# A change to a kernel

A Trainium2 kernel in raw Bass. Each change is traced through the code before it is run; then its result is given, and at the end why.

## The inputs

From the reference program:

~~~python
kernel_name = 'mk_perceiver_d2_seqx_r8_e969d4'
~~~

The reference program's inputs, by name, type and shape:

~~~text
x: float32 [16, 64, 256]
ctx_512: float32 [16, 128, 64]
L0_xattn_Wq: float32 [2048, 256]
L0_xattn_w_kc_q: float32 [16, 128, 192]
L0_xattn_w_kc_kv: float32 [16, 128, 64]
L0_xattn_W_qr: float32 [16, 192, 64]
L0_xattn_W_kr: float32 [16, 64, 64]
L0_xattn_Wo: float32 [256, 2048]
L0_attn_Wq: float32 [256, 256]
L0_attn_Wk: float32 [256, 256]
L0_attn_Wv: float32 [256, 256]
L0_attn_Wo: float32 [256, 256]
L0_ffn_SU_ug: float32 [256]
L0_ffn_SU_dp: float32 [1024]
L0_ffn_Wscale_ug: float32 [2048]
L0_ffn_Wscale_dp: float32 [256]
L0_ffn_W_up: float32 [1024, 256]
L0_ffn_W_gate: float32 [1024, 256]
L0_ffn_W_down: float32 [256, 1024]
L1_xattn_Wq: float32 [256, 256]
L1_xattn_Wkv_expand: float32 [512, 64]
L1_xattn_Wout: float32 [256, 256]
L1_attn_W_qkv: float32 [8192, 256]
L1_attn_W_z: float32 [4096, 256]
L1_attn_W_a: float32 [32, 256]
L1_attn_W_b: float32 [32, 256]
L1_attn_conv_w: float32 [8192, 4]
L1_attn_A_log: float32 [32]
L1_attn_dt_bias: float32 [32]
L1_attn_norm_w: float32 [128]
L1_attn_W_out: float32 [256, 4096]
L1_ffn_gate_w: float32 [32, 256]
L1_ffn_Wg: float32 [32, 96, 256]
L1_ffn_Wu: float32 [32, 96, 256]
L1_ffn_Wd: float32 [32, 256, 96]
~~~

## The kernel

This version passes the check below. Parts that the changes do not touch are left out, as marked.

~~~python
import numpy as np
import concourse.bass as bass
from concourse import mybir
from contextlib import ExitStack
F32 = mybir.dt.float32
ALU = mybir.AluOpType
ACT = mybir.ActivationFunctionType
AX = mybir.AxisListType
P = 128
B, S, D = 16, 64, 256
TILES = B * S // P
DC = D // P
L, DCTX = 128, 64
H0, K0, CQ, R0 = 16, 128, 192, 64
HQ = CQ // 2
NH, HD = 16, 16
PAIRS = NH // 2
INTER = 1024
IC = INTER // P
HK, HV, DK = 16, 32, 128
NE, TOPK, EI = 32, 8, 96
MC = NE * EI // P
MB = NE * EI // 512
SUB = 16
BIG = 1e30
def shape_constants():
    cols, at = [], {}
    def put(name, a):
        a = np.asarray(a, np.float32)
        full = np.zeros((P, a.shape[1]), np.float32)
        full[:a.shape[0]] = a
        at[name] = (sum(c.shape[1] for c in cols), a.shape[1])
        cols.append(full)
    def rope(length, dim):
        inv = (np.float32(1.0) / np.float32(10000.0) ** (np.arange(0, dim, 2, dtype=np.float32) / np.float32(dim))).astype(np.float32)
        f = np.arange(length, dtype=np.float32)[:, None] * inv[None, :]
        return np.repeat(np.sin(f), 2, axis=-1), np.repeat(np.cos(f), 2, axis=-1)
    i, j = np.arange(P)[:, None], np.arange(P)[None, :]
    t, s = np.arange(P)[:, None] % S, np.arange(S)[None, :]
    put("ident", i == j)
    put("after", (i > j) & (i // S == j // S))
    had = np.array([[(-1.0) ** bin(a & b).count("1") for b in range(P)] for a in range(P)])
    put("had", had)
    put("nhad", -had)
    put("tril", t >= s)
    put("upper", t <= s)
    put("eye16", np.tile(np.eye(SUB).reshape(1, -1), (P, 1)))
    put("neg", np.where(t >= s, 0.0, -BIG))
    put("eye", t == s)
    put("rows", np.concatenate([t // SUB == 1, t // SUB == 3, t // (2 * SUB) == 1], axis=1))
    put("head", np.arange(P)[:, None] // HD == np.arange(P // HD)[None, :])
# ... lines 52 to 59 stand in the diff
    put("sink", sk)
    put("coskT", ck.T)
    put("sinkT", sk.T)
    return np.concatenate(cols, axis=1), at
CONSTS, CONST_AT = shape_constants()
def build(nc, d, out):
    root = ExitStack()
    with root:
        def sb(ctx, name, shape):
            return ctx.enter_context(nc.sbuf_tensor(name, shape, F32))
        def semaphores(ctx, names, phase=""):
            made = {n: nc.alloc_semaphore(phase + n) for n in names.split()}
            def retire():
                nc.clear_and_free_semaphores(list(made.values()))
                nc.all_engine_barrier()
            ctx.callback(retire)
            return made
        X = sb(root, "X", [P, TILES, D])
        con = sb(root, "con", [P, CONSTS.shape[1]])
        HT = sb(root, "HT", [P, DC, B * S])
        bn = sb(root, "bn", [P, 4, 6])
        mv = sb(root, "mv", [P, 4, 2])
        ve = sb(root, "ve", [P, 4, 1])
        rstd = sb(root, "rstd", [P, 4, 1])
        hn = sb(root, "hn", [P, 4, D])
        carrier = sb(root, "carrier", [P, 1])
        PS = root.enter_context(nc.psum_tensor("PS", [P, 8, 512], F32))
        def C(name, rows=P):
            o, n = CONST_AT[name]
            return con[0:rows, o:o + n]
        def over(ap, n):
            return ap.unsqueeze(1).broadcast_to([ap.shape[0], n, ap.shape[1]])
        def each(ap, n):
            return ap.unsqueeze(2).broadcast_to([ap.shape[0], ap.shape[1], n])
        def norm_stats(v, i, p, stats, n):
            v.bn_stats(bn[:, p, :], X[:, bass.ds(i * 2 + p, 1), :]).then_inc(stats, 1)
            v.wait_ge(stats, n * 4 + 1)
            v.memset(carrier[:, :], 0.0)
            v.bn_aggr(mv[:, p, :], bn[:, p, :]).then_inc(stats, 1)
            v.wait_ge(stats, n * 4 + 2)
            v.tensor_scalar(ve[:, p, :], mv[:, p, 1:2], 1e-5, None, ALU.add).then_inc(stats, 1)
        def norm_root(g, n, p, stats, rooted):
            g.wait_ge(stats, n * 4 + 3)
            g.tensor_tensor(rstd[:, p, :], ve[:, p, :], C("mhalf")[:, 0:1], ALU.pow).then_inc(rooted, 1)
        def norm_apply(v, i, p, stats, rooted, turned, n):
            v.wait_ge(turned, n + 1)
            v.wait_ge(rooted, n + 1)
            v.tensor_scalar(hn[:, p, :], X[:, bass.ds(i * 2 + p, 1), :], mv[:, p, 0:1], rstd[:, p, :],
                            ALU.subtract, ALU.mult).then_inc(stats, 1)
        def norm_turn(pe, n, p, bank, stats, turned):
            pe.wait_ge(stats, n * 4 + 4)
            for c in range(DC):
                mm = pe.transpose(PS[:, bank, c * P:(c + 1) * P], hn[:, p, c * P:(c + 1) * P], C("ident"))
            mm.then_inc(turned, 1)
        def hT_psum(bank):
            return PS[:, bank, 0:D].rearrange("p (c n) -> p c n", c=DC)
        mid = root.enter_context(ExitStack())
        kvr = sb(mid, "kvr", [P, B, DCTX])
        kvT = sb(mid, "kvT", [DCTX, B, L])
# ... lines 119 to 325 stand in the diff
        phase4(nc, d, sb, semaphores, C, over, each, X, PS, carrier, norm_stats, norm_root, norm_apply, norm_turn, hT_psum)
        with ExitStack() as ctx:
            s = semaphores(ctx, "stored")
            with nc.Block() as block:
                @block.sync
# ... lines 331 to 336 stand in the diff
                "out res stats root turned hT fh fhs ug th fy")
    with ExitStack() as ctx:
        aw, xw, xkv, ug, dn, wsd, su, sud = weights
        b1 = sb(ctx, "b1", [P, SLOTS, 2048])
        b2 = sb(ctx, "b2", [P, SLOTS, 2048])
        hT = sb(ctx, "hT", [P, SLOTS, DC, P])
        qT = sb(ctx, "qT", [P, SLOTS, DC, P])
        oT = sb(ctx, "oT", [P, SLOTS, DC, P])
        vb = sb(ctx, "vb", [P, SLOTS, 2 * PAIRS, 2, HD])
        mx = sb(ctx, "mx", [P, SLOTS, 16])
        rs = sb(ctx, "rs", [P, SLOTS, 16])
        s = semaphores(ctx, "f_prep f_scale f_pe f_act vzero "
                       + " ".join(f"{n}{p}" for n in PER_SLOT.split() for p in range(SLOTS)), "p2_")
        def at(t):
            return t % SLOTS, t // SLOTS
        def queries(p, b):
            return b1[0:DCTX, p, b * 1024:(b + 1) * 1024].rearrange("p (g n) -> p g n", n=P)
# ... lines 354 to 357 left out
        def ctxT(p):
            return b2[:, p, 0:1024].rearrange("p (g n) -> p g n", n=P)
        def keys(p, c, b):
            o = (c * 2 + b) * 512
            return b1[:, p, o:o + 512]
# ... lines 363 to 373 left out
        with nc.Block() as block:
            @block.sync
            def _(sp):
                def load(t):
                    p, n = at(t)
                    if n:
                        sp.wait_ge(s[f"sc{p}"], n * 4)
                    sp.dma_start(b1[0:DCTX, p, :], TTd[:, 2 * t:2 * t + 2, :, :].rearrange("p b h s -> p (b h s)")).then_inc(s[f"tt{p}"], 16)
                load(0); load(1); load(2); load(3); load(4); load(5); load(6); load(7)
            @block.tensor
            def _(pe):
# ... lines 385 to 388 left out
                def score_x(t, b):
                    p, n = at(t)
                    if b == 0:
                        pe.wait_ge(s[f"tt{p}"], n * 16 + 16)
                        if n:
                            pe.wait_ge(s[f"hT{p}"], n * 4)
# ... lines 395 to 412 left out
                def context(t):
                    p, n = at(t)
                    pe.wait_ge(s[f"pt{p}"], n * 4 + 2)
                    for b in range(2):
# ... lines 417 to 419 left out
                        mm.then_inc(s[f"cx{p}"], 1)
# ... lines 421 to 426 left out
                def turn(t, q):
                    p, n = at(t)
                    pe.wait_ge(s[f"stats{p}"], (n * 4 + q) * 4 + 4)
                    for c in range(DC):
                        mm = pe.transpose(PS[:, 2 * p + TURN_BANK[q], c * P:(c + 1) * P], hn[:, p, c * P:(c + 1) * P], C("ident"))
                    mm.then_inc(s[f"turned{p}"], 1)
                def project(t, a):
                    p, n = at(t)
                    wq = aw[:, :, 0:D] if a == 0 else xw[:, :, 0:D]
                    pe.wait_ge(s[f"hT{p}"], n * 4 + 2 * a + 1)
# ... lines 437 to 487 left out
                def hadamard(t):
                    p, n = at(t)
                    pe.wait_ge(s[f"hT{p}"], n * 4 + 2)
# ... lines 491 to 495 left out
                def up_gate(t, b):
# ... lines 497 to 507 left out
                    mm.then_inc(s[f"ug{p}"], 1)
# ... lines 509 to 544 left out
            def _(a):
                def keep_fold():
                    a.wait_ge(s["f_pe"], 1)
                    a.activation(b2[:, 2, :], PS[:, 4:8, :].rearrange("p k n -> p (k n)"), ACT.Copy).then_inc(s["f_act"], 1)
# ... lines 549 to 562 left out
                def keep_hT(t, q):
# ... lines 564 to 628 left out
            def _(g):
# ... lines 630 to 644 left out
                def root(t, q):
                    p, n = at(t)
                    g.wait_ge(s[f"stats{p}"], (n * 4 + q) * 4 + 3)
                    g.tensor_tensor(rstd[:, p, :], ve[:, p, :], C("mhalf")[:, 0:1], ALU.pow).then_inc(s[f"root{p}"], 1)
# ... lines 649 to 658 left out
            def _(v):
# ... lines 660 to 770 left out
def phase3(nc, d, sb, semaphores, C, over, each, X, HT, PS, carrier):
    TK = B * S
    with ExitStack() as ctx:
        ga = sb(ctx, "ga", [P, TILES, 2 * HV])
        with ExitStack() as c2:
# ... lines 776 to 783 left out
            with nc.Block() as block:
                @block.sync
                def _(sp):
                    sp.dma_start(wab[:, :, :], d["gdn_ab"]).then_inc(s["ab_in"], 16)
                    sp.dma_start(al[:, :], d["gdn_al"].partition_broadcast(P)).then_inc(s["ab_in"], 16)
                    sp.dma_start(dtb[:, :], d["gdn_dt"].partition_broadcast(P)).then_inc(s["ab_in"], 16)
                @block.tensor
                def _(pe):
                    pe.wait_ge(s["ab_in"], 48)
                    for n in range(TILES):
                        for k in range(DC):
                            mm = pe.matmul(PS[:, 0, n * 2 * HV:(n + 1) * 2 * HV], HT[:, k, n * P:(n + 1) * P], wab[:, k, :],
                                           start=(k == 0), stop=(k == DC - 1))
                    mm.then_inc(s["ab_mm"], 1)
                @block.vector
                def _(v):
# ... lines 800 to 815 left out
                def _(a):
                    a.wait_ge(s["ab_v"], 2)
                    a.activation(eb, bv, ACT.Exp).then_inc(s["ab_a"], 1)
                    a.activation(al[:, :], al[:, :], ACT.Exp).then_inc(s["ab_a"], 1)
                    a.activation(ea, av, ACT.Abs).then_inc(s["ab_a"], 1)
                    a.wait_ge(s["ab_a"], 3)
                    a.activation(ea, ea, ACT.Exp, scale=-1.0).then_inc(s["ab_a"], 1)
                    a.wait_ge(s["ab_a"], 4)
                    a.activation(ea, ea, ACT.Ln, bias=1.0).then_inc(s["ab_a"], 1)
        KW = DC * 2 * DK
# ... lines 826 to 829 left out
        wk = sb(ctx, "wkq", [P, KW])
# ... lines 831 to 858 left out
        T = sb(ctx, "T", [P, 2, TILES, S])
        TT16 = sb(ctx, "TT16", [P, 2, TILES, S])
        TT = sb(ctx, "TT", [P, 2, TILES, S])
# ... lines 862 to 865 left out
        ms = sb(ctx, "ms", [P, 2, TILES])
# ... lines 867 to 893 left out
        with nc.Block() as block:
            @block.sync
            def _(sp):
# ... lines 897 to 973 left out
            def _(pe):
# ... lines 975 to 1085 left out
                def grow(j, k):
# ... lines 1087 to 1092 left out
                    for m in range(2 * TILES):
                        for b in range(2):
                            r = slice(64 * b, 64 * b + S)
                            turned = TT16 if k == 4 else TT
# ... lines 1097 to 1194 left out
            def _(a):
# ... lines 1196 to 1308 left out
            def _(g):
# ... lines 1310 to 1326 left out
                    g.tensor_tensor(rr[:, par, :], nm[:, :], C("mhalf")[:, 0:2 * TILES], ALU.pow).then_inc(s["rr"], 1)
# ... lines 1328 to 1387 left out
            def _(v):
# ... lines 1389 to 1445 left out
                def sum_o(hv):
                    v.tensor_reduce(ms[:, hv, :], so[:, hv, :].rearrange("p (n c) -> p n c", c=DK), AX.X, ALU.add).then_inc(s["ms"], 1)
# ... lines 1448 to 1450 left out
                def gates(j):
# ... lines 1452 to 1461 left out
                    v.wait_ge(s["ms"], j * 4 + 2)
                    v.tensor_tensor(ms[:, :, :], ms[:, :, :], over(r2[:, j % 2, TILES:2 * TILES], 2), ALU.mult).then_inc(s["ms"], 1)
                    v.wait_ge(s["ms"], j * 4 + 3)
                    v.tensor_scalar(ms[:, :, :], ms[:, :, :], 1.0 / (4 * DK * DK), 1e-6, ALU.mult, ALU.add).then_inc(s["ms"], 1)
# ... lines 1466 to 1517 left out
def phase4(nc, d, sb, semaphores, C, over, each, X, PS, carrier, norm_stats, norm_root, norm_apply, norm_turn, hT_psum):
    W = NE * EI
    with ExitStack() as ctx:
        wr = sb(ctx, "w_router", [P, DC, NE])
# ... lines 1522 to 1524 left out
        hT = sb(ctx, "hT4", [P, 2, DC, P])
# ... lines 1526 to 1534 left out
        s = semaphores(ctx, "wsm wdn " + "".join(f"wup{m} " for m in range(MB)) + " ".join(f"{n}{p}" for n in names.split() for p in range(2)), "p4_")
        with nc.Block() as block:
            @block.sync
            def _(sp):
                sp.dma_start(wr[:, :, :], d["moe_gate"]).then_inc(s["wsm"], 16)
                for m in range(MB):
                    b = slice(m * 512, (m + 1) * 512)
                    sp.dma_start(wg[:, :, b], d["moe_g"][:, :, b]).then_inc(s[f"wup{m}"], 16)
                    sp.dma_start(wu[:, :, b], d["moe_u"][:, :, b]).then_inc(s[f"wup{m}"], 16)
                sp.dma_start(wd[:, :, :], d["moe_d"]).then_inc(s["wdn"], 16)
            @block.tensor
            def _(pe):
                for p in range(2):
                    pe.sem_inc(s[f"turned{p}"], 1)
                pe.wait_ge(s["wsm"], 16)
                with pe.Fori(0, TILES // 2) as i:
# ... lines 1551 to 1553 left out
                    for p in range(2):
                        pe.wait_ge(s[f"hT{p}"], i + 1)
# ... lines 1556 to 1569 left out
                    for p in range(2):
# ... lines 1571 to 1584 left out
                        mm.then_inc(s[f"dn{p}"], 1)
            @block.scalar
            def _(a):
                for p in range(2):
                    a.sem_inc(s[f"aT{p}"], 2)
                with a.Fori(0, TILES // 2) as i:
                    for p in range(2):
                        a.wait_ge(s[f"turned{p}"], i + 2)
                        a.activation(hT[:, p, :, :], hT_psum(4 * p), ACT.Copy).then_inc(s[f"hT{p}"], 1)
# ... lines 1594 to 1600 left out
                    for p in range(2):
                        for m in range(MB):
                            a.wait_ge(s[f"ht{p}"], i * MB + m + 1)
                            a.activation(acT[:, p, m * 512:(m + 1) * 512], PS[:, 4 * p + m % 2, :], ACT.Copy).then_inc(s[f"aT{p}"], 1)
            @block.gpsimd
            def _(g):
                with g.Fori(0, TILES // 2) as i:
                    for p in range(2):
                        norm_root(g, i, p, s[f"stats{p}"], s[f"root{p}"])
            @block.vector
            def _(v):
                for p in range(2):
                    v.sem_inc(s[f"res{p}"], 1)
                    v.sem_inc(s[f"y{p}"], 4)
                with v.Fori(0, TILES // 2) as i:
# ... lines 1616 to 1619 left out
                    for p in range(2):
                        rt = s[f"rt{p}"]
                        v.wait_ge(s[f"lgt{p}"], i + 1)
                        v.tensor_reduce(lm[:, p, :], PS[:, 4 * p + 3, 0:NE], AX.X, ALU.max).then_inc(rt, 1)
                        v.wait_ge(rt, i * 6 + 1)
                        v.tensor_scalar(lg[:, p, :], PS[:, 4 * p + 3, 0:NE], lm[:, p, :], None, ALU.subtract).then_inc(rt, 1)
                    for p in range(2):
# ... lines 1627 to 1633 left out
                        v.tensor_reduce(lm[:, p, :], top[:, p, :], AX.X, ALU.add).then_inc(rt, 1)
# ... lines 1635 to 1640 left out
                    for p in range(2):
                        yy = s[f"y{p}"]
                        y0 = i * (2 * MB + 1) + 4
                        for m in range(MB):
                            out = act[:, p, m * 512:(m + 1) * 512]
                            v.wait_ge(s[f"th{p}"], i * MB + m + 1)
                            v.scalar_tensor_tensor(out, th[:, p, m % 2, :], 1.0, PS[:, 4 * p + 2 * (m % 2), :], ALU.add, ALU.mult).then_inc(yy, 1)
                            v.wait_ge(yy, y0 + 2 * m + 1)
                            v.tensor_tensor(out, out, PS[:, 4 * p + 2 * (m % 2) + 1, :], ALU.mult).then_inc(yy, 1)
                        v.wait_ge(yy, y0 + 2 * MB)
                        x = act[:, p, :].rearrange("p (e i) -> p e i", i=EI)
                        v.tensor_tensor(x, x, each(rw[:, p, :], EI), ALU.mult).then_inc(yy, 1)
                    for p in range(2):
                        v.wait_ge(s[f"dn{p}"], i + 1)
                        t = bass.ds(i * 2 + p, 1)
                        v.tensor_tensor(X[:, t, :], X[:, t, :], PS[:, 4 * p + 2, 0:D].unsqueeze(1), ALU.add).then_inc(s[f"res{p}"], 1)
def layouts(i):
    def T(a):
        return np.ascontiguousarray(a)
    g = {k: np.asarray(v) for k, v in i.items()}
    n = {"consts": CONSTS, "x": g["x"]}
    ctx = g["ctx_512"]
# ... lines 1663 to 1671 stand in the diff
    n["xattn_w"] = np.concatenate([chunks(T(g["L1_xattn_Wq"].T)), chunks(T(g["L1_xattn_Wout"].T))], axis=2)
    n["xattn_kv"] = T(g["L1_xattn_Wkv_expand"].T)
    n["ffn_ug"] = chunks(T(np.concatenate([g["L0_ffn_W_up"], g["L0_ffn_W_gate"]], axis=0).T))
    n["ffn_ws"] = g["L0_ffn_Wscale_ug"].reshape(1, -1)
    n["ffn_dn"] = chunks(T(g["L0_ffn_W_down"].T))
    n["ffn_wsd"] = g["L0_ffn_Wscale_dp"].reshape(1, -1)
    n["ffn_su"] = T(g["L0_ffn_SU_ug"].reshape(DC, P).T)
    n["ffn_sud"] = T(g["L0_ffn_SU_dp"].reshape(IC, P).T)
    wqkv = chunks(T(g["L1_attn_W_qkv"].T))
    wz = chunks(T(g["L1_attn_W_z"].T))
    cw = g["L1_attn_conv_w"].reshape(-1, P, 4)
    wo = chunks(T(g["L1_attn_W_out"].T))
    packs = []
# ... lines 1685 to 1712 left out
~~~

## The check

Each version is built for the chip and then run in the instruction-level simulator with its race detector on. The run must end, and the outputs must be finite and agree with the reference within bounds. A version can fail by a data race, a semaphore race, a deadlock, NaN or inf, wrong values, a read of memory that it has not written, or a refusal by the build. The simulator fills memory that was never written with NaN and refuses most reads of bytes that still belong to an earlier tile.

## Change 1, to the kernel above

~~~diff
--- before.py
+++ after.py
@@ -52,8 +52,10 @@
     put("mhalf", np.full((P, 32), -0.5))
     put("ones", np.ones((P, 1)))
     sq, cq = rope(S, CQ)
-    put("cosq", np.concatenate([cq[:, :HQ].T, cq[:, HQ:].T], axis=1))
-    put("sinq", np.concatenate([sq[:, :HQ].T, sq[:, HQ:].T], axis=1))
+    c0, c1, s0, s1 = cq[:, :HQ].T, cq[:, HQ:].T, sq[:, :HQ].T, sq[:, HQ:].T
+    k = HQ - 64
+    put("cosq", np.concatenate([np.concatenate([x, x[:k]]) for x in (c0, c1)] + [np.concatenate([c0[k:], c1[k:]])], axis=1))
+    put("sinq", np.concatenate([np.concatenate([x, x[:k]]) for x in (s0, s1)] + [np.concatenate([-s0[k:], s1[k:]])], axis=1))
     sk, ck = rope(L, DCTX)
     sk = sk * np.where(np.arange(DCTX) < DCTX // 2, -1.0, 1.0)
     put("cosk", ck)
@@ -119,207 +121,11 @@
         ctT = sb(mid, "ctT", [DCTX, TILES, 2, S])
         TTd = nc.dram_tensor("queries_scratch", (DCTX, B, H0, S), F32, kind="Internal").ap()
         W2 = sb(mid, "W2", [P, H0 // 2, D])
-        with ExitStack() as ctx:
-            cxT = sb(ctx, "cxT", [DCTX, B, L])
-            cxr = sb(ctx, "cxr", [DCTX, B, L])
-            cx = sb(ctx, "cx", [P, B, DCTX])
-            cr = sb(ctx, "cr", [P, B, DCTX])
-            s = semaphores(ctx, "p0_in p0_ct p0_x p0_kv p0_dve p0_stats0 p0_stats1 p0_root0 p0_root1 p0_turned0 p0_turned1 p0_hT0 p0_hT1")
-            with nc.Block() as block:
-                @block.sync
-                def _(sp):
-                    sp.dma_start(con[:, :], d["consts"]).then_inc(s["p0_x"], 16)
-                    sp.dma_start(X[:, :, :], d["x"].rearrange("(n b) s c -> (b s) n c", b=2)).then_inc(s["p0_x"], 16)
-                    sp.dma_start(cxT[:, :, :], d["ctxT"]).then_inc(s["p0_in"], 16)
-                    sp.dma_start(cxr[:, :, :], d["ctxT_rolled"]).then_inc(s["p0_in"], 16)
-                    sp.dma_start(cx[:, :, :], d["ctx"]).then_inc(s["p0_in"], 16)
-                    sp.dma_start(cr[:, :, :], d["ctx_rolled"]).then_inc(s["p0_in"], 16)
-                    sp.dma_start(ctT[:, :, :, :].rearrange("p t b s -> p (t b) s"), d["ctxT"][:, :, 0:S]).then_inc(s["p0_ct"], 16)
-                    sp.wait_ge(s["p0_ct"], 16)
-                @block.vector
-                def _(v):
-                    v.wait_ge(s["p0_x"], 32)
-                    with v.Fori(0, TILES // 2) as i:
-                        for p in range(2):
-                            norm_stats(v, i, p, s[f"p0_stats{p}"], i)
-                        for p in range(2):
-                            norm_apply(v, i, p, s[f"p0_stats{p}"], s[f"p0_root{p}"], s[f"p0_turned{p}"], i)
-                    v.wait_ge(s["p0_in"], 64)
-                    v.tensor_tensor(kvT[:, :, :], cxT[:, :, :], over(C("coskT", DCTX), B), ALU.mult).then_inc(s["p0_dve"], 1)
-                    v.tensor_tensor(cxr[:, :, :], cxr[:, :, :], over(C("sinkT", DCTX), B), ALU.mult).then_inc(s["p0_dve"], 1)
-                    v.tensor_tensor(kvr[:, :, :], cx[:, :, :], over(C("cosk"), B), ALU.mult).then_inc(s["p0_dve"], 1)
-                    v.tensor_tensor(cr[:, :, :], cr[:, :, :], over(C("sink"), B), ALU.mult).then_inc(s["p0_dve"], 1)
-                    v.wait_ge(s["p0_dve"], 2)
-                    v.tensor_tensor(kvT[:, :, :], kvT[:, :, :], cxr[:, :, :], ALU.add).then_inc(s["p0_kv"], 1)
-                    v.wait_ge(s["p0_dve"], 4)
-                    v.tensor_tensor(kvr[:, :, :], kvr[:, :, :], cr[:, :, :], ALU.add).then_inc(s["p0_kv"], 1)
-                @block.gpsimd
-                def _(g):
-                    g.wait_ge(s["p0_x"], 32)
-                    with g.Fori(0, TILES // 2) as i:
-                        for p in range(2):
-                            norm_root(g, i, p, s[f"p0_stats{p}"], s[f"p0_root{p}"])
-                @block.tensor
-                def _(pe):
-                    for p in range(2):
-                        pe.sem_inc(s[f"p0_turned{p}"], 1)
-                    with pe.Fori(0, TILES // 2) as i:
-                        for p in range(2):
-                            pe.wait_ge(s[f"p0_hT{p}"], i + 1)
-                            norm_turn(pe, i, p, p, s[f"p0_stats{p}"], s[f"p0_turned{p}"])
-                @block.scalar
-                def _(a):
-                    for p in range(2):
-                        a.sem_inc(s[f"p0_hT{p}"], 1)
-                    with a.Fori(0, TILES // 2) as i:
-                        for p in range(2):
-                            a.wait_ge(s[f"p0_turned{p}"], i + 2)
-                            a.activation(HT[:, :, bass.ds(i * 2 * P + p * P, P)], hT_psum(p), ACT.Copy).then_inc(s[f"p0_hT{p}"], 1)
         weights = (aw, xw, xkv, ug, dn, wsd, su, sud) = tuple(
             sb(mid, name, shape) for name, shape in
             (("aw", [P, DC, 4 * D]), ("xw", [P, DC, 2 * D]), ("xkv", [DCTX, 2 * D]), ("ug", [P, DC, 2 * INTER]), ("dn", [P, IC, D]),
              ("wsd", [P, D]), ("su", [P, DC]), ("sud", [P, IC])))
-        KW = D + CQ + DCTX + D
-        RW = CQ + DCTX
-        with ExitStack() as ctx:
-            wk = sb(ctx, "wk", [P, 2, KW])
-            wsu = sb(ctx, "wsu", [P, 2 * INTER])
-            tts = sb(ctx, "tts", [DCTX, 2, 512])
-            wr = sb(ctx, "wr", [R0, 2, RW])
-            cw = sb(ctx, "cw", [P, 2, DC, CQ])
-            mw = sb(ctx, "mw", [HQ, 2, 2, DCTX])
-            ra = sb(ctx, "ra", [HQ, 2, 512])
-            rb = sb(ctx, "rb", [HQ, 2, 512])
-            rc = sb(ctx, "rc", [HQ, 2, 512])
-            rd = sb(ctx, "rd", [HQ, 2, 512])
-            r0 = sb(ctx, "r0", [HQ, 2, 512])
-            r1 = sb(ctx, "r1", [HQ, 2, 512])
-            s = semaphores(ctx, "p1_w0 p1_w1 p1_c p1_mw p1_w2 p1_cs p1_ms p1_w2s p1_q0 p1_q1 p1_prod0 p1_prod1 p1_rope0 p1_rope1 p1_t0 p1_t1 p1_ts0 p1_ts1 p1_st0 p1_st1 p1_next p1_ug")
-            with nc.Block() as block:
-                @block.sync
-                def _(sp):
-                    def load(h, p):
-                        sp.dma_start(wk[:, p, :], d["l0x_k"][bass.ds(h, 1), :, :].rearrange("a p n -> (a p) n")).then_inc(s[f"p1_w{p}"], 16)
-                        sp.dma_start(wr[:, p, :], d["l0x_r"][bass.ds(h, 1), :, :].rearrange("a p n -> (a p) n")).then_inc(s[f"p1_w{p}"], 16)
-                    for p in range(2):
-                        load(p, p)
-                        sp.sem_inc(s[f"p1_st{p}"], 16)
-                    sp.dma_start(dn[:, :, :], d["ffn_dn"]).then_inc(s["p1_next"], 16)
-                    sp.dma_start(wsu[:, :], d["ffn_ws"].partition_broadcast(P)).then_inc(s["p1_ug"], 16)
-                    sp.dma_start(ug[:, :, :], d["ffn_ug"]).then_inc(s["p1_ug"], 16)
-                    sp.dma_start(wsd[:, :], d["ffn_wsd"].partition_broadcast(P)).then_inc(s["p1_next"], 16)
-                    sp.dma_start(su[:, :], d["ffn_su"]).then_inc(s["p1_next"], 16)
-                    sp.dma_start(sud[:, :], d["ffn_sud"]).then_inc(s["p1_next"], 16)
-                    sp.dma_start(aw[:, :, :], d["attn_w"]).then_inc(s["p1_next"], 16)
-                    sp.dma_start(xw[:, :, :], d["xattn_w"]).then_inc(s["p1_next"], 16)
-                    sp.dma_start(xkv[:, :], d["xattn_kv"]).then_inc(s["p1_next"], 16)
-                    def store(h):
-                        for f in range(2):
-                            sp.wait_ge(s[f"p1_ts{f}"], h + 2)
-                            sp.dma_start(TTd[:, f * 8:(f + 1) * 8, bass.ds(h, 1), :].rearrange("p b a s -> p b (a s)"), tts[:, f, :].rearrange("p (b s) -> p b s", s=S)).then_inc(s[f"p1_st{f}"], 16)
-                    with sp.Fori(0, H0 // 2 - 1) as i:
-                        for p in range(2):
-                            sp.wait_ge(s["p1_w2"], i * 2 + p + 1)
-                            load(i * 2 + p + 2, p)
-                            store(i * 2 + p)
-                    for h in (H0 - 2, H0 - 1):
-                        store(h)
-                    for f in range(2):
-                        sp.wait_ge(s[f"p1_st{f}"], H0 * 16 + 16)
-                    sp.wait_ge(s["p1_next"], 7 * 16)
-                @block.tensor
-                def _(pe):
-                    for f in range(2):
-                        pe.sem_inc(s[f"p1_t{f}"], 1)
-                    def fold(i, p):
-                        pe.wait_ge(s[f"p1_w{p}"], i * 32 + 32)
-                        pe.wait_ge(s["p1_w2s"], i * 2 + p + 1)
-                        for c in range(DC):
-                            mm = pe.matmul(PS[:, 0, c * CQ:(c + 1) * CQ], wk[:, p, c * P:(c + 1) * P],
-                                           wk[:, p, D:D + CQ], start=True, stop=True)
-                        mm.then_inc(s["p1_c"], 1)
-                        for c in range(2):
-                            mm = pe.matmul(PS[0:HQ, 1, c * DCTX:(c + 1) * DCTX], wr[:, p, c * HQ:(c + 1) * HQ],
-                                           wr[:, p, CQ:RW], start=True, stop=True)
-                        mm.then_inc(s["p1_mw"], 1)
-                        pe.matmul(PS[64 * p:64 * p + DCTX, 1, P:P + D], wk[:, p, D + CQ:D + CQ + DCTX],
-                                  wk[:, p, D + CQ + DCTX:KW], start=True, stop=True).then_inc(s["p1_w2"], 1)
-                    def queries(i, p, last):
-                        h = i * 2 + p
-                        pe.wait_ge(s["p1_cs"], h + 1)
-                        for f in range(2):
-                            for c in range(2):
-                                for k in range(DC):
-                                    mm = pe.matmul(PS[0:HQ, 2 + 2 * f + c, :], cw[:, p, k, c * HQ:(c + 1) * HQ],
-                                                   HT[:, k, f * 512:(f + 1) * 512], start=(k == 0), stop=(k == DC - 1))
-                            mm.then_inc(s[f"p1_q{f}"], 1)
-                        pe.wait_ge(s["p1_ms"], h + 1)
-                        for f in range(2):
-                            pe.wait_ge(s[f"p1_rope{f}"], h * 2 + 2)
-                            pe.wait_ge(s[f"p1_ts{f}"], h + 1)
-                            pe.matmul(PS[0:DCTX, 6 + f, :], mw[:, p, 0, :], r0[:, f, :], start=True, stop=False)
-                            pe.matmul(PS[0:DCTX, 6 + f, :], mw[:, p, 1, :], r1[:, f, :], start=False, stop=True).then_inc(s[f"p1_t{f}"], 1)
-                            if f == 0 and not last:
-                                fold(i + p, 1 - p)
-                    fold(0, 0)
-                    with pe.Fori(0, H0 // 2 - 1) as i:
-                        for p in range(2):
-                            queries(i, p, False)
-                    for p in range(2):
-                        queries(H0 // 2 - 1, p, p == 1)
-                @block.scalar
-                def _(a):
-                    a.sem_inc(s["p1_w2s"], 1)
-                    for f in range(2):
-                        a.sem_inc(s[f"p1_ts{f}"], 1)
-                    def folded(i, p):
-                        h = i * 2 + p
-                        a.wait_ge(s["p1_c"], h + 1)
-                        a.activation(cw[:, p, :, :], PS[:, 0, 0:DC * CQ].rearrange("p (c n) -> p c n", c=DC), ACT.Copy).then_inc(s["p1_cs"], 1)
-                        a.wait_ge(s["p1_w2"], h + 1)
-                        a.activation(mw[:, p, :, :], PS[0:HQ, 1, 0:2 * DCTX].rearrange("p (c n) -> p c n", c=2), ACT.Copy).then_inc(s["p1_ms"], 1)
-                        a.activation(W2[64 * p:64 * p + DCTX, bass.ds(i, 1), :], PS[64 * p:64 * p + DCTX, 1, P:P + D].unsqueeze(1), ACT.Copy).then_inc(s["p1_w2s"], 1)
-                    def queries(i, p, last):
-                        h = i * 2 + p
-                        for f in range(2):
-                            a.wait_ge(s[f"p1_t{f}"], h + 2)
-                            a.wait_ge(s[f"p1_st{f}"], h * 16 + 16)
-                            a.activation(tts[:, f, :], PS[0:DCTX, 6 + f, :], ACT.Copy).then_inc(s[f"p1_ts{f}"], 1)
-                            if f == 0 and not last:
-                                folded(i + p, 1 - p)
-                    folded(0, 0)
-                    with a.Fori(0, H0 // 2 - 1) as i:
-                        for p in range(2):
-                            queries(i, p, False)
-                    for p in range(2):
-                        queries(H0 // 2 - 1, p, p == 1)
-                @block.gpsimd
-                def _(g):
-                    g.wait_ge(s["p1_ug"], 32)
-                    for k in range(DC):
-                        g.tensor_tensor(ug[:, k, :], ug[:, k, :], wsu[:, :], ALU.mult)
-                @block.vector
-                def _(v):
-                    def table(name, c):
-                        return over(C(name, HQ)[:, c * S:(c + 1) * S], 512 // S)
-                    def view(ap):
-                        return ap.rearrange("p (b s) -> p b s", s=S)
-                    with v.Fori(0, H0 // 2) as i:
-                        for p in range(2):
-                            h = i * 2 + p
-                            for f in range(2):
-                                prod, rope = s[f"p1_prod{f}"], s[f"p1_rope{f}"]
-                                q0, q1 = view(PS[0:HQ, 2 + 2 * f, :]), view(PS[0:HQ, 3 + 2 * f, :])
-                                v.wait_ge(s[f"p1_q{f}"], h + 1)
-                                v.wait_ge(s[f"p1_t{f}"], h + 1)
-                                v.tensor_tensor(view(ra[:, f, :]), q0, table("cosq", 0), ALU.mult).then_inc(prod, 1)
-                                v.tensor_tensor(view(rb[:, f, :]), q1, table("sinq", 0), ALU.mult).then_inc(prod, 1)
-                                v.tensor_tensor(view(rc[:, f, :]), q1, table("cosq", 1), ALU.mult).then_inc(prod, 1)
-                                v.tensor_tensor(view(rd[:, f, :]), q0, table("sinq", 1), ALU.mult).then_inc(prod, 1)
-                                v.wait_ge(prod, h * 4 + 2)
-                                v.tensor_tensor(r0[:, f, :], ra[:, f, :], rb[:, f, :], ALU.subtract).then_inc(rope, 1)
-                                v.wait_ge(prod, h * 4 + 4)
-                                v.tensor_tensor(r1[:, f, :], rc[:, f, :], rd[:, f, :], ALU.add).then_inc(rope, 1)
+        phase1(nc, d, sb, semaphores, C, over, X, HT, PS, con, carrier, bn, mv, ve, rstd, hn, kvr, kvT, ctT, TTd, W2, weights)
         phase2(nc, d, sb, semaphores, C, over, each, X, HT, PS, carrier, bn, mv, ve, rstd, hn, kvr, kvT, ctT, TTd, W2, weights)
         mid.close()
         phase3(nc, d, sb, semaphores, C, over, each, X, HT, PS, carrier)
@@ -331,6 +137,294 @@
                 def _(sp):
                     sp.dma_start(out.rearrange("(n b) s c -> (b s) n c", b=2), X[:, :, :]).then_inc(s["stored"], 16)
                     sp.wait_ge(s["stored"], 16)
+def phase1(nc, d, sb, semaphores, C, over, X, HT, PS, con, carrier, bn, mv, ve, rstd, hn, kvr, kvT, ctT, TTd, W2, weights):
+    KW = D + CQ + DCTX + D
+    RW = CQ + DCTX
+    QT = HQ - 64
+    TILE_BANK = (2, 3, 2, 3, 5, 6, 5, 6)
+    with ExitStack() as ctx:
+        aw, xw, xkv, ug, dn, wsd, su, sud = weights
+        cxT = sb(ctx, "cxT", [DCTX, B, L])
+        cxr = sb(ctx, "cxr", [DCTX, B, L])
+        cx = sb(ctx, "cx", [P, B, DCTX])
+        cr = sb(ctx, "cr", [P, B, DCTX])
+        wk = sb(ctx, "wk", [P, 2, KW])
+        wr = sb(ctx, "wr", [R0, 2, RW])
+        wsu = sb(ctx, "wsu", [P, 2 * INTER])
+        cw = sb(ctx, "cw", [P, 2, DC, 3 * P])
+        mw = sb(ctx, "mw", [P, 2, 3, P])
+        ra = sb(ctx, "ra", [P, 2, 512])
+        rb = sb(ctx, "rb", [P, 2, 512])
+        rc = sb(ctx, "rc", [P, 2, 512])
+        rd = sb(ctx, "rd", [P, 2, 512])
+        re = sb(ctx, "re", [P, 2, 512])
+        rf = sb(ctx, "rf", [P, 2, 512])
+        sw = sb(ctx, "sw", [P, 2, 512])
+        rot = sb(ctx, "rot", [P, 2, 3, 512])
+        tts = sb(ctx, "tts", [P, 2, 512])
+        s = semaphores(ctx, "xa xb cons ctx ctt w0 w1 ug next zero kv kvd stats norm root turned hT cf wf cs ms ws "
+                            "q0 q1 sw0 sw1 prod0 prod1 last0 last1 rope0 rope1 t0 t1 ts0 ts1 st0 st1", "p1_")
+        PAIRS0 = H0 // 2
+        def qbank(f, t):
+            return 2 + 3 * f + t
+        def view(ap):
+            return ap.rearrange("p (b s) -> p b s", s=S)
+        with nc.Block() as block:
+            @block.sync
+            def _(sp):
+                def load(h):
+                    if h > 1:
+                        sp.wait_ge(s["wf"], h - 1)
+                    sp.dma_start(wk[:, h % 2, :], d["l0x_k"][h:h + 1, :, :].rearrange("a p n -> (a p) n")).then_inc(s[f"w{h % 2}"], 16)
+                    sp.dma_start(wr[:, h % 2, :], d["l0x_r"][h:h + 1, :, :].rearrange("a p n -> (a p) n")).then_inc(s[f"w{h % 2}"], 16)
+                def store(u, f):
+                    sp.wait_ge(s[f"ts{f}"], u + 1)
+                    for i in range(2):
+                        h = 2 * u + i
+                        sp.dma_start(TTd[:, f * 8:(f + 1) * 8, h:h + 1, :].rearrange("p b a s -> p b (a s)"),
+                                     view(tts[64 * i:64 * i + DCTX, f, :])).then_inc(s[f"st{f}"], 16)
+                def ahead(u):
+                    if u == 0:
+                        sp.dma_start(dn[:, :, :], d["ffn_dn"]).then_inc(s["next"], 16)
+                        sp.dma_start(wsd[:, :], d["ffn_wsd"].partition_broadcast(P)).then_inc(s["next"], 16)
+                    if u == 1:
+                        sp.dma_start(wsu[:, :], d["ffn_ws"].partition_broadcast(P)).then_inc(s["ug"], 16)
+                        sp.dma_start(su[:, :], d["ffn_su"]).then_inc(s["next"], 16)
+                        sp.dma_start(sud[:, :], d["ffn_sud"]).then_inc(s["next"], 16)
+                    if u == 2:
+                        sp.dma_start(ug[:, :, :], d["ffn_ug"]).then_inc(s["ug"], 16)
+                    if u == 3:
+                        sp.dma_start(aw[:, :, :], d["attn_w"]).then_inc(s["next"], 16)
+                    if u == 4:
+                        sp.dma_start(xw[:, :, :], d["xattn_w"]).then_inc(s["next"], 16)
+                        sp.dma_start(xkv[:, :], d["xattn_kv"]).then_inc(s["next"], 16)
+                half = TILES // 2
+                x = d["x"].rearrange("(n b) s c -> (b s) n c", b=2)
+                sp.dma_start(X[:, 0:half, :], x[:, 0:half, :]).then_inc(s["xa"], 16)
+                sp.dma_start(con[:, :], d["consts"]).then_inc(s["cons"], 16)
+                sp.dma_start(X[:, half:TILES, :], x[:, half:TILES, :]).then_inc(s["xb"], 16)
+                load(0)
+                load(1)
+                sp.dma_start(cxT[:, :, :], d["ctxT"]).then_inc(s["ctx"], 16)
+                sp.dma_start(cxr[:, :, :], d["ctxT_rolled"]).then_inc(s["ctx"], 16)
+                sp.dma_start(cx[:, :, :], d["ctx"]).then_inc(s["ctx"], 16)
+                sp.dma_start(cr[:, :, :], d["ctx_rolled"]).then_inc(s["ctx"], 16)
+                sp.dma_start(ctT[:, :, :, :].rearrange("p t b s -> p (t b) s"), d["ctxT"][:, :, 0:S]).then_inc(s["ctt"], 16)
+                load(2)
+                load(3)
+                for u in range(PAIRS0):
+                    ahead(u)
+                    if u + 2 < PAIRS0:
+                        load(2 * u + 4)
+                    store(u, 0)
+                    if u + 2 < PAIRS0:
+                        load(2 * u + 5)
+                    store(u, 1)
+                for f in range(2):
+                    sp.wait_ge(s[f"st{f}"], PAIRS0 * 32)
+                sp.wait_ge(s["ctt"], 16)
+                sp.wait_ge(s["next"], 7 * 16)
+            @block.tensor
+            def _(pe):
+                def turn(t):
+                    pe.wait_ge(s["norm"], t + 1)
+                    if t >= 2 and t % 4 >= 2:
+                        pe.wait_ge(s["hT"], t - 1)
+                    for c in range(DC):
+                        mm = pe.transpose(PS[:, TILE_BANK[t], c * P:(c + 1) * P], hn[:, t % 4, c * P:(c + 1) * P], C("ident"))
+                    mm.then_inc(s["turned"], 1)
+                def fold(h):
+                    p = h % 2
+                    pe.wait_ge(s[f"w{p}"], (h // 2) * 32 + 32)
+                    if h > 0:
+                        pe.wait_ge(s["ws"], h)
+                    for c in range(DC):
+                        mm = pe.matmul(PS[:, 0, c * CQ:(c + 1) * CQ], wk[:, p, c * P:(c + 1) * P],
+                                       wk[:, p, D:D + CQ], start=True, stop=True)
+                    mm.then_inc(s["cf"], 1)
+                    kr = wr[:, p, CQ:RW]
+                    if p == 0:
+                        for t in range(2):
+                            pe.matmul(PS[0:HQ, 1, t * DCTX:(t + 1) * DCTX], wr[:, p, t * HQ:(t + 1) * HQ], kr, start=True, stop=True)
+                    else:
+                        for t in range(2):
+                            pe.matmul(PS[HQ:P, 1, t * DCTX:(t + 1) * DCTX], wr[:, p, t * QT:(t + 1) * QT], kr, start=True, stop=True,
+                                      tile_position=(0, HQ))
+                        pe.matmul(PS[:, 1, 2 * DCTX:3 * DCTX], wr[:, p, 2 * QT:CQ], kr, start=True, stop=True)
+                    pe.matmul(PS[64 * p:64 * p + DCTX, 1, D:2 * D], wk[:, p, D + CQ:D + CQ + DCTX],
+                              wk[:, p, D + CQ + DCTX:KW], start=True, stop=True).then_inc(s["wf"], 1)
+                def queries(u, f):
+                    if f == 0:
+                        pe.wait_ge(s["cs"], u * 3 + 3)
+                    if u == 0:
+                        pe.wait_ge(s["hT"], 4 * f + 4)
+                    else:
+                        pe.wait_ge(s[f"ts{f}"], u)
+                    for t in range(3):
+                        for k in range(DC):
+                            mm = pe.matmul(PS[:, qbank(f, t), :], cw[:, u % 2, k, t * P:(t + 1) * P],
+                                           HT[:, k, f * 512:(f + 1) * 512], start=(k == 0), stop=(k == DC - 1))
+                    mm.then_inc(s[f"q{f}"], 1)
+                def keys(u, f):
+                    if f == 0:
+                        pe.wait_ge(s["ms"], u * 3 + 3)
+                    pe.wait_ge(s[f"rope{f}"], u * 3 + 3)
+                    for t in range(3):
+                        mm = pe.matmul(PS[:, qbank(f, 0), :], mw[:, u % 2, t, :], rot[:, f, t, :], start=(t == 0), stop=(t == 2))
+                    mm.then_inc(s[f"t{f}"], 1)
+                pe.wait_ge(s["cons"], 16)
+                for t in range(4):
+                    turn(t)
+                fold(0)
+                fold(1)
+                pe.wait_ge(s["zero"], 1)
+                for u in range(PAIRS0):
+                    queries(u, 0)
+                    if u == 0:
+                        for t in range(4, 8):
+                            turn(t)
+                    queries(u, 1)
+                    if u + 1 < PAIRS0:
+                        fold(2 * u + 2)
+                    keys(u, 0)
+                    if u + 1 < PAIRS0:
+                        fold(2 * u + 3)
+                    keys(u, 1)
+            @block.scalar
+            def _(a):
+                def keep_hT(t):
+                    a.wait_ge(s["turned"], t + 1)
+                    a.activation(HT[:, :, t * P:(t + 1) * P], PS[:, TILE_BANK[t], 0:D].rearrange("p (c n) -> p c n", c=DC),
+                                 ACT.Copy).then_inc(s["hT"], 1)
+                def folded(h):
+                    u, p = h // 2, h % 2
+                    x = PS[:, 0, 0:DC * CQ].rearrange("p (k n) -> p k n", k=DC)
+                    y = PS[:, 1, 0:2 * DCTX].rearrange("p (t n) -> p t n", t=2)
+                    a.wait_ge(s["cf"], h + 1)
+                    if p == 0:
+                        for t in range(2):
+                            z = a.activation(cw[:, u % 2, :, t * P:t * P + HQ], x[:, :, t * HQ:(t + 1) * HQ], ACT.Copy)
+                        z.then_inc(s["cs"], 1)
+                    else:
+                        for t in range(2):
+                            z = a.activation(cw[:, u % 2, :, t * P + HQ:(t + 1) * P], x[:, :, t * QT:(t + 1) * QT], ACT.Copy)
+                        z.then_inc(s["cs"], 1)
+                        a.activation(cw[:, u % 2, :, 2 * P:3 * P], x[:, :, 2 * QT:CQ], ACT.Copy).then_inc(s["cs"], 1)
+                    a.wait_ge(s["wf"], h + 1)
+                    if h < 4:
+                        a.wait_ge(s["zero"], 1)
+                    if p == 0:
+                        a.activation(mw[0:HQ, u % 2, 0:2, 0:DCTX], y[0:HQ, :, :], ACT.Copy).then_inc(s["ms"], 1)
+                    else:
+                        a.activation(mw[HQ:P, u % 2, 0:2, DCTX:P], y[HQ:P, :, :], ACT.Copy).then_inc(s["ms"], 1)
+                        a.activation(mw[:, u % 2, 2, DCTX:P], PS[:, 1, 2 * DCTX:3 * DCTX], ACT.Copy).then_inc(s["ms"], 1)
+                    a.activation(W2[64 * p:64 * p + DCTX, u, :], PS[64 * p:64 * p + DCTX, 1, D:2 * D], ACT.Copy).then_inc(s["ws"], 1)
+                def swap(u, f):
+                    a.wait_ge(s[f"q{f}"], u + 1)
+                    if u > 0:
+                        a.wait_ge(s[f"rope{f}"], u * 3)
+                    x = PS[:, qbank(f, 2), :]
+                    a.activation(sw[0:64, f, :], x[64:P, :], ACT.Copy)
+                    a.activation(sw[64:P, f, :], x[0:64, :], ACT.Copy).then_inc(s[f"sw{f}"], 1)
+                def keep_keys(u, f):
+                    a.wait_ge(s[f"t{f}"], u + 1)
+                    if u > 0:
+                        a.wait_ge(s[f"st{f}"], u * 32)
+                    a.activation(tts[:, f, :], PS[:, qbank(f, 0), :], ACT.Copy).then_inc(s[f"ts{f}"], 1)
+                for t in range(4):
+                    keep_hT(t)
+                folded(0)
+                folded(1)
+                for u in range(PAIRS0):
+                    if u == 0:
+                        for t in range(4, 8):
+                            keep_hT(t)
+                    swap(u, 0)
+                    swap(u, 1)
+                    if u + 1 < PAIRS0:
+                        folded(2 * u + 2)
+                    keep_keys(u, 0)
+                    if u + 1 < PAIRS0:
+                        folded(2 * u + 3)
+                    keep_keys(u, 1)
+            @block.gpsimd
+            def _(g):
+                g.memset(mw[:, :, :, :], 0.0).then_inc(s["zero"], 1)
+                g.wait_ge(s["cons"], 16)
+                for t in range(TILES):
+                    g.wait_ge(s["stats"], t * 3 + 3)
+                    g.tensor_tensor(rstd[:, t % 4, :], ve[:, t % 4, :], C("mhalf")[:, 0:1], ALU.pow).then_inc(s["root"], 1)
+                g.wait_ge(s["ug"], 32)
+                for k in range(DC):
+                    g.tensor_tensor(ug[:, k, :], ug[:, k, :], wsu[:, :], ALU.mult)
+            @block.vector
+            def _(v):
+                def norm_stats(t):
+                    p = t % 4
+                    v.bn_stats(bn[:, p, :], X[:, t, :]).then_inc(s["stats"], 1)
+                    v.wait_ge(s["stats"], t * 3 + 1)
+                    v.memset(carrier[:, :], 0.0)
+                    v.bn_aggr(mv[:, p, :], bn[:, p, :]).then_inc(s["stats"], 1)
+                    v.wait_ge(s["stats"], t * 3 + 2)
+                    v.tensor_scalar(ve[:, p, :], mv[:, p, 1:2], 1e-5, None, ALU.add).then_inc(s["stats"], 1)
+                def norm_apply(t):
+                    p = t % 4
+                    if t >= 4:
+                        v.wait_ge(s["turned"], t - 3)
+                    v.wait_ge(s["root"], t + 1)
+                    v.tensor_scalar(hn[:, p, :], X[:, t, :], mv[:, p, 0:1], rstd[:, p, :],
+                                    ALU.subtract, ALU.mult).then_inc(s["norm"], 1)
+                def table(name, t):
+                    return over(C(name)[:, t * S:(t + 1) * S], 512 // S)
+                def rope(u, f):
+                    a, b, c = (view(PS[:, qbank(f, t), :]) for t in range(3))
+                    prod, done = s[f"prod{f}"], s[f"rope{f}"]
+                    v.wait_ge(s[f"q{f}"], u + 1)
+                    if u > 0:
+                        v.wait_ge(s[f"t{f}"], u)
+                    v.tensor_tensor(view(ra[:, f, :]), a, table("cosq", 0), ALU.mult).then_inc(prod, 1)
+                    v.tensor_tensor(view(rb[:, f, :]), b, table("sinq", 0), ALU.mult).then_inc(prod, 1)
+                    v.tensor_tensor(view(rc[:, f, :]), b, table("cosq", 1), ALU.mult).then_inc(prod, 1)
+                    v.tensor_tensor(view(rd[:, f, :]), a, table("sinq", 1), ALU.mult).then_inc(prod, 1)
+                    v.wait_ge(prod, u * 4 + 2)
+                    v.tensor_tensor(rot[:, f, 0, :], ra[:, f, :], rb[:, f, :], ALU.subtract).then_inc(done, 1)
+                    v.wait_ge(prod, u * 4 + 4)
+                    v.tensor_tensor(rot[:, f, 1, :], rc[:, f, :], rd[:, f, :], ALU.add).then_inc(done, 1)
+                    v.wait_ge(s[f"sw{f}"], u + 1)
+                    v.tensor_tensor(view(re[:, f, :]), c, table("cosq", 2), ALU.mult).then_inc(s[f"last{f}"], 1)
+                    v.tensor_tensor(view(rf[:, f, :]), view(sw[:, f, :]), table("sinq", 2), ALU.mult).then_inc(s[f"last{f}"], 1)
+                    v.wait_ge(s[f"last{f}"], u * 2 + 2)
+                    v.tensor_tensor(rot[:, f, 2, :], re[:, f, :], rf[:, f, :], ALU.add).then_inc(done, 1)
+                def latent(k):
+                    if k == 0:
+                        v.wait_ge(s["ctx"], 64)
+                        v.tensor_tensor(kvT[:, :, :], cxT[:, :, :], over(C("coskT", DCTX), B), ALU.mult).then_inc(s["kvd"], 1)
+                    if k == 1:
+                        v.tensor_tensor(cxr[:, :, :], cxr[:, :, :], over(C("sinkT", DCTX), B), ALU.mult).then_inc(s["kvd"], 1)
+                    if k == 2:
+                        v.wait_ge(s["kvd"], 2)
+                        v.tensor_tensor(kvT[:, :, :], kvT[:, :, :], cxr[:, :, :], ALU.add).then_inc(s["kv"], 1)
+                    if k == 3:
+                        v.tensor_tensor(kvr[:, :, :], cx[:, :, :], over(C("cosk"), B), ALU.mult).then_inc(s["kvd"], 1)
+                    if k == 4:
+                        v.tensor_tensor(cr[:, :, :], cr[:, :, :], over(C("sink"), B), ALU.mult).then_inc(s["kvd"], 1)
+                    if k == 5:
+                        v.wait_ge(s["kvd"], 4)
+                        v.tensor_tensor(kvr[:, :, :], kvr[:, :, :], cr[:, :, :], ALU.add).then_inc(s["kv"], 1)
+                v.wait_ge(s["xa"], 16)
+                for t in range(TILES):
+                    if t == TILES // 2:
+                        v.wait_ge(s["xb"], 16)
+                    norm_stats(t)
+                    if t > 0:
+                        norm_apply(t - 1)
+                norm_apply(TILES - 1)
+                v.wait_ge(s["cons"], 16)
+                for u in range(PAIRS0):
+                    rope(u, 0)
+                    rope(u, 1)
+                    if 1 <= u <= 6:
+                        latent(u - 1)
 def phase2(nc, d, sb, semaphores, C, over, each, X, HT, PS, carrier, bn, mv, ve, rstd, hn, kvr, kvT, ctT, TTd, W2, weights):
     SLOTS = 4
     PER_SLOT = ("tt sc sm ex nr nn tp pt cx ct qk vm q vv kb av ot "
@@ -1663,9 +1757,13 @@
     rolled = np.concatenate([ctx[..., DCTX // 2:], ctx[..., :DCTX // 2]], axis=-1)
     n["ctx"], n["ctx_rolled"] = T(ctx.transpose(1, 0, 2)), T(rolled.transpose(1, 0, 2))
     n["ctxT"], n["ctxT_rolled"] = T(ctx.transpose(2, 0, 1)), T(rolled.transpose(2, 0, 1))
-    n["l0x_k"] = np.concatenate([g["L0_xattn_Wq"].reshape(H0, K0, D), g["L0_xattn_w_kc_q"], g["L0_xattn_w_kc_kv"],
+    k = HQ - 64
+    order = np.concatenate([np.arange(k), HQ + np.arange(k), np.arange(k, HQ), np.arange(HQ + k, CQ)])
+    kcq, qr = g["L0_xattn_w_kc_q"].copy(), g["L0_xattn_W_qr"].copy()
+    kcq[1::2], qr[1::2] = kcq[1::2][:, :, order], qr[1::2][:, order, :]
+    n["l0x_k"] = np.concatenate([g["L0_xattn_Wq"].reshape(H0, K0, D), kcq, g["L0_xattn_w_kc_kv"],
                                  g["L0_xattn_Wo"].T.reshape(H0, K0, D)], axis=2)
-    n["l0x_r"] = np.concatenate([g["L0_xattn_W_qr"].transpose(0, 2, 1), g["L0_xattn_W_kr"].transpose(0, 2, 1)], axis=2)
+    n["l0x_r"] = np.concatenate([qr.transpose(0, 2, 1), g["L0_xattn_W_kr"].transpose(0, 2, 1)], axis=2)
     def chunks(a):
         return T(a.reshape(-1, P, a.shape[1]).transpose(1, 0, 2))
     n["attn_w"] = np.concatenate([chunks(g["L0_attn_" + w]) for w in ("Wq", "Wk", "Wv", "Wo")], axis=2)
~~~

### Trace

1. The hunks in order.
 - Constants: `cosq` and `sinq` become three 64-column blocks of 128 rows.
 - `build`: the old p0 and p1 blocks go and `phase1(...)` is called.
 - New `phase1`: buffers `cxT`…`tts`; banks 0 and 1 (folds), 2-4 and 5-7 (queries), `TILE_BANK` for transposes; 38 semaphores with prefix `p1_`.
 - `layouts`: odd heads of `kcq` and `qr` are permuted by `order`.

2. Constants and permutation. HQ = 96, so k = QT = 32. Block 0 is c0 (96 rows) plus c0[:32]; block 2 is c0[32:] above c1[32:], 64+64 rows. `order` is 0..31, 96..127, 32..95, 128..191. The odd head's columns 0:32 go to tile 0 rows 96:128, 32:64 to tile 1 rows 96:128, and 64:192 to tile 2. Tile 2 therefore holds first-half rows on 0:64 and second-half rows on 64:128, matching the table. Old formulas: r0 = q0·cos0 − q1·sin0, r1 = q1·cos1 + q0·sin1. With `sw` swapped, block 2 of `sinq` (−s0, then s1) gives both. `qr[1::2][:, order, :]` permutes the same 192 axis. The values agree.

3. Space, in bytes per partition. `con` has 1836 columns, 7344. Root: 8192+7344+8192+4096+164 = 27988. Mid: 4096+8192+4096+8192 = 24576. Weights: 39976. Phase 1: context buffers 24576, `wk` 6144, `wr` 2048, `wsu` 8192, `cw` 6144, `mw` 3072, six rope buffers 24576, `sw` 4096, `rot` 12288, `tts` 4096, together 95232. The sum is 187772, below about 208 KiB. Later phases grow by 512 bytes through `con`; phase 3's full allocation list is not printed.

4. Norm loop. Stats reach 3 per tile; t=0 waits at 1, 2 and GpSimd at 3; t=7 at 22, 23, 24. Can slot reuse at t=4 hurt? `ve[:, 0]` is rewritten in `norm_stats(4)`, after `norm_apply(0)` waited `root` ≥ 1, so GpSimd has read it. `hn` slot 0 at t=4 waits `turned` ≥ 1, and at t=7 slot 3 waits ≥ 4. `rstd` for t=4 is written after stats 15, behind `norm_apply(0)` on the vector queue. X halves are guarded by `xa` and `xb`, and `mhalf` and `ident` by `cons`.

5. Transposes. Tiles 0..3 use banks 2,3,2,3. `turn(2)` waits `hT` ≥ 1, `turn(3)` ≥ 2, `turn(6)` ≥ 5, `turn(7)` ≥ 6: each is the evacuation of the same bank. `queries(0,0)` writes banks 2-4 after `hT` ≥ 4; `queries(0,1)` writes 5-7 after `hT` ≥ 8.

6. Does the start-up order lock? PE runs turn 0..3, fold 0, fold 1, queries(0,0), turn 4..7, queries(0,1). ACT runs keep_hT 0..3, folded 0, 1, keep_hT 4..7, swap(0,0), swap(0,1). Vector finishes all eight norms needing only `turned` ≥ 4, then `rope(0,0)`. fold(1) needs `ws` ≥ 1 from folded(0), which needs `zero`; the memset is GpSimd's first instruction and waits on nothing. No cycle.

7. Steady state, u=3. PE: queries(3,0), queries(3,1), fold 8, keys(3,0), fold 9, keys(3,1). ACT: swaps, folded 8, keep_keys 0, folded 9, keep_keys 1. Sync: load(10) waits `wf` ≥ 9 (fold 8), store(3,0) `ts0` ≥ 4, load(11) `wf` ≥ 10 (fold 9), store(3,1). fold 9 waits `ws` ≥ 9, supplied by folded(8), ahead of keep_keys(3,0). All in step. At u=7 there are no folds or loads, and u=6 has folds 14 and 15 but no loads, as load(15) was issued at u=5.

8. DMA counts. Each `w{p}` gains 32 per head, and load(h+2) is gated on `wf` ≥ h+1, after PE consumed that count, so no foreign increment can fill a wait. `st{f}` gains 32 per u; keep_keys(u) waits u·32 before the next `ts`, hence before the next store. Final 256 matches. `next` receives dn, wsd, su, sud, aw, xw, xkv, seven times 16. `ug` gets two, `ctx` four, `ctt` one.

9. Query banks. Can `queries(u,f)` overwrite banks still read? It waits `ts{f}` ≥ u; keep_keys(u−1) waited `t`, keys(u−1) waited `rope` ≥ 3u, and the third rope increment follows `last` and `sw`. All three banks are free. keys writes bank 2+3f only after `rope` ≥ 3u+3, so vector's reads of it are over.

10. Can ACT and Vector meet in a bank? swap reads bank 4 or 7 while rope's first four products read 2, 3 or 5, 6. Vector's read of `c` follows `v.wait_ge(s[f"sw{f}"], u + 1)`. The PSUM page of the Trainium skill raises an error even for reads against reads in one bank × quadrant, so this wait is what keeps them apart. The first swap copy has no increment; the page states ScalarE's queue is strict FIFO, and the increment sits on the second.

11. Fold banks. fold(h) waits `ws` ≥ h, set by the last ACT read of h−1 in banks 0 and 1. PE writes bank 1 while ACT reads bank 0. ACT enters bank 1 after `wf`. Every fold matmul in bank 1 is its own start/stop group, so cleared written-bits lose no partial sum. Read areas were written: y[0:96] by even folds, y[96:128] and columns 128:192 by odd folds, W2's columns 256:512.

12. Double buffers. `cw` slot (u+1)%2 is rewritten after `cf` of fold 2u+2, behind queries(u−1) on PE, whose matmuls complete in order. `mw` slot likewise, behind keys(u−1). cs and ms give 1+2 per pair, matching u·3+3. All 384 `cw` columns are written. `mw`'s unwritten parts come from the memset; ACT waits `zero` for h < 4, covering both slots, and later copies touch only the same nonzero blocks, so zeros remain.

13. Rope buffers. `rot` is rewritten after `t{f}` ≥ u, `sw` after `rope` ≥ 3u, `tts` after `st`. `prod` 4 per u and `last` 2 per u match the waits.

14. Operand legality. `PS[HQ:P, 1, ...]` with M = 32, K = 64 and `tile_position=(0, HQ)`: the TensorE page gives row from the operands' start (0) and column from the output start (96), both multiples of 32, so the position matches. Whether the builder accepts 64 rows by 32 columns there is not printed. ACT's `sw[0:64]` from `x[64:P]` shifts by whole quadrants; each operand has its own start address. Each product has only one PSUM input, and SBUF pairs start at partition 0.

15. Latent part. k = 0..5 run at u = 1..6; `ctx` ≥ 64 precedes, `kvd` ≥ 2 and ≥ 4 follow their products. The unwaited `kv` was unwaited before as well, with the block end following.

16. Weighing. No fault was met. The riskiest new access is the shared bank of swap and `c`, closed by the `sw{f}` wait; next is the explicit tile position at column 96, which agrees with its operands. Residual doubt lies in the builder's acceptance of it and in phase 3 space. The forecast is a pass.

Verdict before the run: it passes the check (chance of passing: 86 in 100).

### Result

The version passed the check. It also gave the right result on a Trainium2 chip.

## Why change 1 passed

A near version failed with a data race:

~~~text
PsumBankConflict: PSUM bank conflict (core 0): Activation READ(PS) and the earlier PE WRITE(PS) both use PSUM bank 1, partitions 0-31, and nothing orders them: the earlier instruction is PE instruction #13 and engine Activation is only synchronized with PE instructions through #12.
Prior Instruction I-189 :  PE Matmult out=[dt.float32@PS_set+768:[[4096, 64], [1, 256]]] in=[dt.float32@wk_set+512:[[1536, 128], [1, 256]], dt.float32@wk_set+448:[[1536, 128], [1, 64]]] start_tensor_calc=True stop_tensor_calc=True tile_size=(128, 64) tile_position=(0, 0)  update:S[p1_wf]++1
[cut]
~~~

From that version to this one (the hunks that bear on the fault; 3 others are left out):

~~~diff
--- before.py
+++ after.py
@@ -312,5 +311,5 @@
                         z.then_inc(s["cs"], 1)
                         a.activation(cw[:, u % 2, :, 2 * P:3 * P], x[:, :, 2 * QT:CQ], ACT.Copy).then_inc(s["cs"], 1)
-                    a.wait_ge(s["mf"], h + 1)
+                    a.wait_ge(s["wf"], h + 1)
                     if h < 4:
                         a.wait_ge(s["zero"], 1)
~~~

The easiest break is PSUM bank 1 in `fold`. It holds two results: the key columns 0:192, which ACT copies to `mw`, and columns 256:512, which ACT copies to `W2`. ACT enters it only after `a.wait_ge(s["wf"], h + 1)`, and `wf` is raised by the last matmul of the fold. The next fold waits `ws` ≥ h, raised by ACT's last read of the previous one.

The near version raised `mf` after the key matmuls and let ACT copy keys on that. The `W2` matmul followed on PE in the same bank, so ACT could read columns 0:128 while PE wrote 256:512. Its message names that write (`PS_set+768`, `wk_set+512`, update of `p1_wf`), with ACT synchronized only through PE #12. Counting eight transposes and two plus two matmuls gives 12, so #13 is fold(0)'s `W2` matmul. The ACT instruction is cut; likely it is the copy of `y[0:HQ, :, :]`.

The deciding rule is stated by the PSUM page and the message: two engines must not touch one bank and 32-partition quadrant at once, even in disjoint columns. This version moves the `wf` wait ahead of both readers. The near version on a chip is not run; the page reports `PSUM_COLLISION` for such a pair.

The trace in hindsight. The forecast was right. Step 11 decided it: "ACT enters bank 1 after `wf`" is the line whose weaker form failed in the near version, though step 16 ranked the bank shared by `swap` and `c` as riskier. The recounts of 38 semaphores, 1836 columns, 187772 bytes and the waits at u=3 agree with the code. Two doubts rested on what is not printed: phase 3's allocations in step 3 and the builder's view of 64 rows by 32 columns at `tile_position=(0, HQ)` in step 14. The pass settles both, and the right result on the chip supports the tile position there as well.

To carry over. When one PSUM bank holds several matmul results, check that the reader on another engine waits for the last matmul writing that bank and quadrant, not only for the one that produced its columns, or that each later matmul there waits for the reader, as the next fold does with `ws`.
